# A change to a kernel

A Trainium2 kernel in raw Bass. Each change is traced through the code before it is run; then its result is given, and at the end why.

## The inputs

From the reference program:

~~~python
kernel_name = 'mk_audio_tower_d1_tok_audfeat512_r4_3da636'
_drawn_inputs = setup_inputs
def setup_inputs(seed: int=0):
    np.random.seed(seed)
    _w = jnp.asarray
    def _rec_inputs():
        import jax
        import jax.numpy as jnp
        _rk = jax.random.key(seed)
        x = -0.000392918 + 0.999932 * jax.random.normal(jax.random.fold_in(_rk, 1), (64, 125, 128), jnp.float32)
        return x
    x = _rec_inputs()
    def _L0_tok_setup():
        import jax, jax.numpy as jnp
        import numpy as np
        from jax import lax
        B, T, D = (32, 256, 128)
        UNITS, WINDOW = (128, 3)
        key = jax.random.key(seed)
        k1, k2 = jax.random.split(key)
        x = jax.random.normal(k1, (B, T, D), dtype=jnp.float32)
        kernel = jax.random.normal(k2, (WINDOW, D, UNITS * 3), dtype=jnp.float32) * 0.05
        return {'x': x, 'kernel': kernel}
    _L0_tok_all = _L0_tok_setup()
    _L0_tok_in = {k: v for k, v in _L0_tok_all.items() if k in ('kernel',)}
    del _L0_tok_all
    def _L0_attn_setup():
        import jax, jax.numpy as jnp
        import numpy as np
        BATCH, SEQ, CH, ORDER = (4, 2048, 128, 64)
        def _rtf_kernel(A, B, L):
            C = A.shape[0]
            a = jnp.concatenate([jnp.ones((C, 1), A.dtype), A], axis=-1)
            a_f = jnp.fft.rfft(a, n=L, axis=-1)
            b_f = jnp.fft.rfft(B, n=L, axis=-1)
            return jnp.fft.irfft(b_f / a_f, n=L, axis=-1)
        key = jax.random.key(seed)
        k1, k2, k3 = jax.random.split(key, 3)
        x = jax.random.normal(k1, (BATCH, SEQ, CH), dtype=jnp.float32)
        A = 0.01 * jax.random.normal(k2, (CH, ORDER), dtype=jnp.float32)
        B = 0.01 * jax.random.normal(k3, (CH, ORDER), dtype=jnp.float32)
        h0 = jnp.zeros((1,), dtype=jnp.float32)
        return {'x': x, 'A': A, 'B': B, 'h0': h0}
    _L0_attn_all = _L0_attn_setup()
    _L0_attn_in = {k: v for k, v in _L0_attn_all.items() if k in ('A', 'B', 'h0')}
    del _L0_attn_all
    def _L0_ffn_setup():
        import jax, jax.numpy as jnp
        import numpy as np
        TOP_K = 2
        key = jax.random.key(seed)
        k1, k2, k3, k4 = jax.random.split(key, 4)
        B, S, D, F, E = (4, 128, 128, 512, 16)
        hidden_states = jax.random.normal(k1, (B, S, D), dtype=jnp.float32)
        gate_weight = jax.random.normal(k2, (E, D), dtype=jnp.float32) * 0.02
        w1 = jax.random.normal(k3, (E, F, D), dtype=jnp.float32) * 0.02
        w2 = jax.random.normal(k4, (E, D, F), dtype=jnp.float32) * 0.02
        return {'hidden_states': hidden_states, 'gate_weight': gate_weight, 'w1': w1, 'w2': w2}
    _L0_ffn_all = _L0_ffn_setup()
    _L0_ffn_in = {k: v for k, v in _L0_ffn_all.items() if k in ('gate_weight', 'w1', 'w2')}
    del _L0_ffn_all
    return {'x': x, 'L0_tok_kernel': _L0_tok_in['kernel'], 'L0_attn_A': _L0_attn_in['A'], 'L0_attn_B': _L0_attn_in['B'], 'L0_attn_h0': _L0_attn_in['h0'], 'L0_ffn_gate_weight': _L0_ffn_in['gate_weight'], 'L0_ffn_w1': _L0_ffn_in['w1'], 'L0_ffn_w2': _L0_ffn_in['w2']}
def setup_inputs(seed=0):
    import zlib
    import numpy as np
    out = dict(_drawn_inputs(seed))
    spreads = {}
    factors = {'L0_attn_A': 5.213}
    for name, (base, spread) in spreads.items():
        noise = np.random.default_rng([zlib.crc32(name.encode()), seed]).standard_normal(out[name].shape)
        drawn = base * np.exp(spread * noise) if base else spread * noise
        out[name] = jnp.asarray(drawn.astype(out[name].dtype))
    for name, factor in factors.items():
        out[name] = (out[name] * factor).astype(out[name].dtype)
    return out
~~~

## The kernel

This version passes the check below. Parts that the changes do not touch are left out, as marked.

~~~python
from contextlib import ExitStack
import numpy as np
import concourse.bass as bass
from concourse import mybir
FP32 = mybir.dt.float32
BF16 = mybir.dt.bfloat16
I32 = mybir.dt.int32
ALU = mybir.AluOpType
ACT = mybir.ActivationFunctionType
AX = mybir.AxisListType
B, TIN, D = 64, 125, 128
WIN = 3
T = TIN - WIN + 1
ORDER = 64
NF = T // 2 + 1
E, FF = 16, 512
EPS = 1e-5
CB = 4
NCH = B // CB
CW = CB * T
XW = CB * TIN
XBUF = 4
CG = 8
NCG = D // CG
KROW = 256
HB = 8
NHB = B // HB
SLOT = 128
NTOK = B * T
NT = (2 * NTOK + E * (SLOT - 1)) // SLOT
GBUF = 6
assert NT % GBUF == 0 and NT <= 256
SPLIT = 112
EXPO = 32
NEG = -3.0e38
ARENA = 11128
def tables():
    n = np.arange(ORDER, dtype=np.float64)[:, None]
    k = np.arange(NF, dtype=np.float64)[None, :]
# ... lines 40 to 43 left out
    out = {
# ... lines 45 to 47 left out
        "rank": np.tile(E - np.arange(E)[None, :], (128, 1)),
    }
    return {k: v.astype(np.float32) for k, v in out.items()}
def build(nc, x, wconv, fa, fb, h0, gate, w1, w2, dft, idft, code, rank, out, kpad, table):
    ctx = ExitStack()
    def sb(name, shape, dt=FP32):
        return ctx.enter_context(nc.sbuf_tensor(name, shape, dt))
    def pb(name):
        return ctx.enter_context(nc.psum_tensor(name, [128, 512], FP32))
    def sem(name):
        return ctx.enter_context(nc.semaphore(name))
    with ctx:
        BIG = sb("BIG", [128, 2 * E * FF])
        hank = BIG[:, 0:D * T].rearrange("p (c t) -> p c t", c=D)
        esum = BIG[:, 0:E * FF]
        w2_sb = BIG[:, E * FF:2 * E * FF].rearrange("p (e f) -> p e f", e=E)
        w1T = sb("w1T", [128, E * FF])
        H = sb("H", [128, B, D])
        XN = sb("XN", [128, B, D])
        arena = sb("arena", [128, ARENA])
        used = [0]
        def carve(*dims, dt=FP32):
            n = int(np.prod(dims))
# ... lines 71 to 80 left out
            return part
        wk = carve(WIN, 3 * D)
        xin = carve(XBUF, CB, D)
        xT = carve(2, XW)
        w1in = carve(2, 4, D)
        zg = carve(2, CW)
        fg = carve(2, CW)
# ... lines 88 to 93 left out
        x2T = carve(2, 4, T)
        L = carve(B, E)
        LW = carve(B, E)
        OHS = carve(2, B, E)
        OH = [OHS[:, 0], OHS[:, 1]]
        cum = carve(E, B)
        tot = carve(E, B)
        G = carve(GBUF, D)
        maskb = carve(B * E, dt=BF16)
        ohl = carve(4, 128, dt=BF16)
        ohh = carve(4, NT + NT % 2, dt=BF16)
        posi = carve(3, 2 * B, dt=I32)
        hilo = carve(2, 2 * B)
        GT = carve(2, SLOT)
        st2 = carve(2, HB * 6).rearrange("p a (q n) -> p a q n", q=HB)
        small = carve(7, E)
        y = carve(2, E)
        S = OHS.rearrange("p a b e -> p (a b e)").rearrange("p (k f) -> p k f", k=4)
        RT = x2T.rearrange("p a b t -> p (a b) t")
        gl0 = gl[:, 0].rearrange("p c b -> p (c b)")
        gl1 = gl[:, 1].rearrange("p c b -> p (c b)")
# ... lines 115 to 122 left out
        eid = lw[0:1, 2 * NT:3 * NT].bitcast(I32)
# ... lines 124 to 136 left out
        kp = H[:, B - 2:B].rearrange("p a n -> p (a n)")
        abT = XN[0:ORDER, B - 3:B - 1]
        code_sb = sb("code_sb", [128, B])
# ... lines 140 to 142 left out
        mm2 = sb("mm2", [128, 2, 3, HB])
        ve2 = sb("ve2", [128, 2, HB])
        rs2 = sb("rs2", [128, 2, HB])
        trib = sb("trib", [128, 128], BF16)
        oneb = sb("oneb", [128, 128], BF16)
        smi = sb("smi", [128, 2, E], I32)
        iotb = sb("iotb", [128, NT], BF16)
# ... lines 150 to 152 left out
        P = [pb(f"P{n}") for n in range(8)]
        PG, PX, PH, PR, PW = P[0:3], P[3], P[4], P[5:7], P[7]
        const_in = sem("const_in")
        wk_in = sem("wk_in")
        ab_in = sem("ab_in")
        x_in = [sem(f"x_in{n}") for n in range(XBUF)]
        w1_in = [sem(f"w1_in{n}") for n in range(2)]
        w2_in = sem("w2_in")
        kpad_out = sem("kpad_out")
        hank_in = sem("hank_in")
        table_out = sem("table_out")
        zero_out = sem("zero_out")
        out_done = sem("out_done")
        pool_const = sem("pool_const")
        pool_step = sem("pool_step")
        ident_ok = sem("ident_ok")
        x_transposed = sem("x_transposed")
        xT_ready = sem("xT_ready")
        gate_mm = sem("gate_mm")
        gate_act = sem("gate_act")
        w1_transposed = sem("w1_transposed")
# ... lines 174 to 185 left out
        filt_step = sem("filt_step")
        conv_mm = sem("conv_mm")
# ... lines 188 to 190 left out
        ve2_ready = sem("ve2_ready")
        rstd2 = sem("rstd2")
        xn2_ready = sem("xn2_ready")
        x2_transposed = sem("x2_transposed")
        x2T_ready = sem("x2T_ready")
        logits_mm = sem("logits_mm")
        route_step = sem("route_step")
        mask_ready = sem("mask_ready")
        prefix_mm = sem("prefix_mm")
        diff_ready = sem("diff_ready")
        wgt_ready = sem("wgt_ready")
        onehot = sem("onehot")
        code_mm = sem("code_mm")
        idx_ready = sem("idx_ready")
        eid_ready = sem("eid_ready")
        esum_clear = sem("esum_clear")
# ... lines 207 to 219 left out
        xr = x.rearrange("(n b) t d -> n t b d", b=CB)
        w1r = w1.rearrange("e (q p) d -> e p q d", p=128)
        FILT_EV, FILT_LAST = 4, 12
        block = ctx.enter_context(nc.Block())
        @block.sync
        def _(sp):
            sp.dma_start(xin[0:TIN, 0], xr[0]).then_inc(x_in[0], 16)
# ... lines 227 to 239 left out
            for c in range(2, NCH):
                sp.wait_ge(w1_transposed, c - 1)
                sp.dma_start(w1in[:, c % 2], w1r[c]).then_inc(w1_in[c % 2], 16)
                if c + 2 < NCH and c + 2 >= XBUF:
                    sp.wait_ge(x_transposed, c + 3 - XBUF)
                    sp.dma_start(xin[0:TIN, (c + 2) % XBUF], xr[c + 2]).then_inc(x_in[(c + 2) % XBUF], 16)
                if c == 2:
                    sp.wait_ge(filt_step, FILT_LAST)
                    sp.dma_start(kpad, kp[:]).then_inc(kpad_out, 16)
                    sp.wait_ge(kpad_out, 16)
                    sp.dma_start(hank, bass.AP(kpad.tensor, 0, [[1, 128], [KROW, D], [1, T]])).then_inc(hank_in, 16)
            sp.wait_ge(conv_mm, NCG)
            sp.dma_start(w2_sb, w2.rearrange("e d f -> d e f")).then_inc(w2_in, 16)
            tv = table[1:, :].rearrange("(b t) d -> t b d", t=T)
            for g in range(NHB):
                sp.wait_ge(xn2_ready, g + 1)
                for lo, hi in ((0, SPLIT), (SPLIT, T)):
                    sp.dma_start(tv[lo:hi, g * HB:(g + 1) * HB], XN[lo:hi, g * HB:(g + 1) * HB]).then_inc(table_out, 16)
            sp.wait_ge(esum_clear, 1)
            sp.dma_start(table[0:1, :], esum[0:1, 0:D]).then_inc(zero_out, 16)
            ov = out.rearrange("b t d -> t b d")
            for g in range(NHB):
# ... lines 262 to 266 left out
        def _(pool):
# ... lines 268 to 304 left out
            for g in range(NHB):
                pool.wait_ge(ve2_ready, g + 1)
                if g >= 2:
                    pool.wait_ge(xn2_ready, g - 1)
                nc.gpsimd.tensor_tensor(rs2[0:T, g % 2], ve2[0:T, g % 2], mhalf[0:T], ALU.pow).then_inc(rstd2, 1)
            pool.wait_ge(idx_ready, 1)
            pool.wait_ge(table_out, 2 * NHB * 16)
            pool.wait_ge(zero_out, 16)
            for n in range(NT):
# ... lines 314 to 320 left out
        def _(pe):
            def x_transposes(c, k, nth):
                pe.wait_ge(x_in[k], 16 * (nth + 1))
                if not (isinstance(c, int) and c == 0):
                    pe.wait_ge(xT_ready, c)
                for q in range(CB):
                    mm = nc.tensor.transpose(PX[:, q * TIN:(q + 1) * TIN], xin[0:TIN, k, q], ident[0:TIN, 0:TIN])
                mm.then_inc(x_transposed, 1)
            def gates(c, k, first):
                pe.wait_ge(xT_ready, c + 1)
                xv = xT[:, k].rearrange("p (b t) -> p b t", b=CB)
                for g in range(3):
                    if not first:
                        pe.wait_ge(gate_act, 3 * c - 3 + g + 1)
                    for w in range(WIN):
                        mm = nc.tensor.matmul(PG[g][:, 0:CW], wk[:, w, g * D:(g + 1) * D], xv[:, :, w:w + T],
                                              start=(w == 0), stop=(w == WIN - 1))
                    mm.then_inc(gate_mm, 1)
            def h_transposes(c, k, first, second):
                pe.wait_ge(h_ready, c + 1)
# ... lines 341 to 350 left out
            def w1_transposes(e, k, nth, first):
                pe.wait_ge(w1_in[k], 16 * (nth + 1))
                if not first:
                    pe.wait_ge(w1T_ready, e)
                for q in range(4):
                    mm = nc.tensor.transpose(PW[:, q * 128:(q + 1) * 128], w1in[:, k, q], ident[:])
                mm.then_inc(w1_transposed, 1)
# ... lines 358 to 370 left out
            mm = nc.tensor.transpose(PW[:, 256:256 + E], gate_in[:], ident[0:E, 0:E])
            mm.then_inc(filt_mm, 1)
            x_transposes(1, 1, 0)
            pe.wait_ge(wk_in, 16)
            gates(0, 0, True)
            pe.wait_ge(filt_ev, 1)
            for n, which in enumerate((1, 1, 0, 0)):
# ... lines 378 to 405 left out
                w1_transposes(c - 1, (c - 1) % 2, (c - 1) // 2, False)
            h_transposes(NCH - 1, (NCH - 1) % 2, False, False)
            w1_transposes(NCH - 1, (NCH - 1) % 2, (NCH - 1) // 2, False)
            pe.wait_ge(hank_in, 16)
            pe.wait_ge(xn1_ready, NCH)
            for g in range(NCG):
                if g >= 3:
                    pe.wait_ge(gelu_done, g - 2)
                for j in range(CG):
                    c = g * CG + j
                    mm = nc.tensor.matmul(PG[g % 3][0:T, j * B:(j + 1) * B], hank[0:T, c, :], XN[0:T, :, c],
                                          start=True, stop=True)
                mm.then_inc(conv_mm, 1)
            for n in range(2 * NHB):
                pe.wait_ge(xn2_ready, n // 2 + 1)
                if n >= 2:
                    pe.wait_ge(x2T_ready, n - 1)
                for q in range(4):
                    mm = nc.tensor.transpose(PR[n % 2][:, q * T:(q + 1) * T], XN[0:T, 4 * n + q], ident[0:T, 0:T])
# ... lines 425 to 432 left out
                mm = nc.tensor.matmul(P[2 + h][0:128, :], oneb[0:T, :], maskb[0:T, h * 512:(h + 1) * 512],
                                      start=True, stop=True)
            mm.then_inc(prefix_mm, 1)
            pe.wait_ge(onehot, 1)
            pe.wait_ge(route_step, 1)
            for n in range(2 * B):
                pe.wait_ge(onehot, n + 1)
                mm = nc.tensor.matmul(P[4][:, 0:NT], ohl[0:T, n % 4], ohh[0:T, n % 4, 0:NT], start=(n == 0), stop=(n == 2 * B - 1))
                mm.then_inc(code_mm, 1)
            pe.wait_ge(R_ready, 1)
            for g in range(NHB):
# ... lines 444 to 448 left out
            def g_transpose(n, k, nth):
                pe.wait_ge(gathered[k], 16 * (nth + 1))
                if not (isinstance(n, int) and n < 2):
                    pe.wait_ge(GT_ready, n - 1)
                nc.tensor.transpose(P[4 + k % 2][:, 0:SLOT], G[:, k], ident[:]).then_inc(g_transposed, 1)
            def expert(n, k, first):
                e = pe.value_load(eid[0:1, bass.ds(n, 1)], min_val=0, max_val=E - 1)
                pe.wait_ge(GT_ready, n + 1)
                if not first:
                    pe.wait_ge(silu_done, n - 3)
                nc.tensor.matmul(P[k % 4][:, :], GT[:, k % 2], w1T[:, bass.ds(e * FF, FF)],
                                 start=True, stop=True).then_inc(expert_mm, 1)
            pe.wait_ge(idx_ready, 1)
            pe.wait_ge(tail_ev, NHB)
            pe.wait_ge(eid_ready, 1)
            for n in range(12):
                g_transpose(n, n % GBUF, n // GBUF)
                if n >= 1:
                    expert(n - 1, n - 1, n - 1 < 4)
            with pe.Fori(1, NT // 12) as i:
                for k in range(12):
                    g_transpose(i * 12 + k, k % GBUF, i * 2 + k // GBUF)
                    expert(i * 12 + (k - 1), (k - 1) % 12, False)
            for n in range(NT // 12 * 12, NT):
                g_transpose(n, n % GBUF, n // GBUF)
                expert(n - 1, (n - 1) % 12, False)
            expert(NT - 1, (NT - 1) % 12, False)
            pe.wait_ge(esum_step, NT)
            for e in range(E):
                if e >= 4:
# ... lines 479 to 493 left out
        def _(act):
            def gate_acts(c, k, first):
                for g, (dst, func) in enumerate(((zg, ACT.Tanh), (fg, ACT.Sigmoid), (og, ACT.Sigmoid))):
                    act.wait_ge(gate_mm, 3 * c + g + 1)
                    if not first and g == 0:
                        act.wait_ge(h_ready, c - 1)
                        act.wait_ge(hR_ready, c - 1)
                    nc.scalar.activation(dst[:, k], PG[g][:, 0:CW], func).then_inc(gate_act, 1)
            def copy_xT(c, k, first):
                act.wait_ge(x_transposed, c + 1)
                if not first:
                    act.wait_ge(gate_mm, 3 * c - 3)
                nc.scalar.copy(xT[:, k], PX[:, 0:XW]).then_inc(xT_ready, 1)
            def copy_H(c):
                act.wait_ge(h_transposed, c + 1)
                nc.scalar.copy(H[0:T, bass.ds(c * CB, CB)].rearrange("p b c -> p (b c)") if not isinstance(c, int)
                               else H[0:T, c * CB:(c + 1) * CB].rearrange("p b c -> p (b c)"),
                               PH[0:T, :]).then_inc(H_ready, 1)
            def copy_w1T(e):
                act.wait_ge(w1_transposed, e + 1)
                nc.scalar.copy(w1T[:, bass.ds(e * FF, FF)] if not isinstance(e, int) else w1T[:, e * FF:(e + 1) * FF],
                               PW[:, :]).then_inc(w1T_ready, 1)
# ... lines 516 to 522 left out
            gate_acts(1, 1, True)
            copy_H(0)
            copy_w1T(0)
            for c in range(2, 4):
                copy_xT(c + 1, (c + 1) % 2, False)
                gate_acts(c, c % 2, False)
                copy_H(c - 1)
                copy_w1T(c - 1)
            with act.Fori(1, NCH // 4 - 1) as i:
                for k in range(4):
                    c = i * 4 + k
                    copy_xT(c + 1, (k + 1) % 2, False)
# ... lines 535 to 549 left out
                nc.scalar.activation(gl[0:T, g % 2].rearrange("p c b -> p (c b)"), PG[g % 3][0:T, :],
                                     ACT.Gelu_apprx_tanh).then_inc(gelu_done, 1)
            for n in range(2 * NHB):
                act.wait_ge(x2_transposed, n + 1)
                if n >= 2:
                    act.wait_ge(logits_mm, n - 1)
                nc.scalar.copy(x2T[:, n % 2].rearrange("p b t -> p (b t)"), PR[n % 2][:, 0:4 * T]).then_inc(x2T_ready, 1)
            act.wait_ge(diff_ready, 1)
            nc.scalar.activation(wgt[0:T, 1], wgt[0:T, 0], ACT.Sigmoid)
            nc.scalar.activation(wgt[0:T, 2], wgt[0:T, 0], ACT.Sigmoid, scale=-1.0).then_inc(wgt_ready, 1)
            for g in range(NHB):
                act.wait_ge(tail_mm, g + 1)
                nc.scalar.copy(RT[:, g, 0:T], P[6 + g % 2][:, 0:T]).then_inc(tail_ev, 1)
            def copy_GT(n, k, first):
                act.wait_ge(g_transposed, n + 1)
                if not first:
                    act.wait_ge(expert_mm, n - 1)
                nc.scalar.copy(GT[:, k % 2], P[4 + k % 2][:, 0:SLOT]).then_inc(GT_ready, 1)
            def silu(n, k, first):
                act.wait_ge(expert_mm, n + 1)
                if not first:
                    act.wait_ge(esum_step, n - 3)
                nc.scalar.activation(S[:, k % 4], P[k % 4][:, :], ACT.Silu).then_inc(silu_done, 1)
# ... lines 573 to 577 left out
                for k in range(12):
                    copy_GT(i * 12 + k, k, False)
                    silu(i * 12 + (k - 2), (k - 2) % 12, False)
            for n in range(NT // 12 * 12, NT):
                copy_GT(n, n, False)
                silu(n - 2, (n - 2) % 12, False)
            for n in range(NT - 2, NT):
# ... lines 585 to 592 left out
        def _(dve):
# ... lines 594 to 619 left out
            def stats(c, k):
                dve.wait_ge(h_transposed, c + 1)
                for q in range(CB):
                    a = v.bn_stats(st1[0:T, k, q], PR[k][0:T, q * D:(q + 1) * D])
                a.then_inc(bn1, 1)
                dve.wait_ge(bn1, 4 * c + 1)
                moments(st1[0:T, k], mm1[0:T, k], ve1[0:T, k], bn1, 4 * c + 1, ve1_ready)
            def norm(c, k):
                dve.wait_ge(rstd1, c + 1)
                for q in range(CB):
                    at = c * CB + q
                    dst = XN[0:T, at] if isinstance(at, int) else XN[0:T, bass.ds(at, 1)].rearrange("p a c -> p (a c)")
                    a = v.tensor_scalar(dst, PR[k][0:T, q * D:(q + 1) * D], mm1[0:T, k, 0, q:q + 1], rs1[0:T, k, q:q + 1],
                                        ALU.subtract, ALU.mult)
                a.then_inc(xn1_ready, 1)
            cell(0, 0)
            steps = [0]
            def fstep(ins):
                steps[0] += 1
                ins.then_inc(filt_step, 1)
                dve.wait_ge(filt_step, steps[0])
# ... lines 641 to 663 left out
            assert steps[0] + 1 == FILT_LAST, steps[0]
            stats(0, 0)
            for c in range(2, 4):
                cell(c, c % 2)
                stats(c - 1, (c - 1) % 2)
                norm(c - 2, c % 2)
            with dve.Fori(1, NCH // 4) as i:
                for k in range(4):
                    c = i * 4 + k
                    cell(c, k % 2)
                    stats(c - 1, (k + 1) % 2)
                    norm(c - 2, k % 2)
            stats(NCH - 1, (NCH - 1) % 2)
            norm(NCH - 2, NCH % 2)
            norm(NCH - 1, (NCH - 1) % 2)
            dve.wait_ge(H_ready, NCH)
# ... lines 680 to 685 left out
            dve.wait_ge(H_added, NCG)
            def norm2(g):
                dve.wait_ge(rstd2, g + 1)
                for q in range(HB):
                    b = g * HB + q
                    a = v.tensor_scalar(XN[0:T, b], H[0:T, b], mm2[0:T, g % 2, 0, q:q + 1], rs2[0:T, g % 2, q:q + 1],
                                        ALU.subtract, ALU.mult)
                a.then_inc(xn2_ready, 1)
# ... lines 694 to 703 left out
            def step(ins):
                rs[0] += 1
                ins.then_inc(route_step, 1)
                dve.wait_ge(route_step, rs[0])
            v.memset(esum[:, :], 0.0).then_inc(esum_clear, 1)
            dve.wait_ge(logits_mm, 2 * NHB)
            dve.wait_ge(const_in, 32)
            for h in range(2):
                a = v.tensor_copy(L[0:T, h * 32:(h + 1) * 32].rearrange("p b e -> p (b e)"), P[h][0:T, :])
            step(a)
            def per_b(n):
                return mx[0:T, n].unsqueeze(2).to_broadcast([T, B, E])
            rk = rank_sb[0:T].unsqueeze(1).to_broadcast([T, B, E])
# ... lines 717 to 760 left out
            step(v.tensor_copy(posi[0:T, 0], pos[0:T]))
            v.tensor_scalar(posi[0:T, 1], posi[0:T, 0], 7, None, ALU.arith_shift_right)
            step(v.tensor_scalar(posi[0:T, 2], posi[0:T, 0], SLOT - 1, None, ALU.bitwise_and))
            step(v.tensor_copy(hilo[0:T], posi[0:T, 1:3]))
            dve.wait_ge(pool_const, 2)
            for n in range(2 * B):
                if n >= 4:
                    dve.wait_ge(code_mm, n - 3)
                v.tensor_scalar(ohl[0:T, n % 4], iotb[0:T, 0:128], hilo[0:T, 1, n:n + 1], None, ALU.is_equal)
                v.tensor_scalar(ohh[0:T, n % 4, 0:NT], iotb[0:T], hilo[0:T, 0, n:n + 1], code_sb[0:T, n % B:n % B + 1],
                                ALU.is_equal, ALU.mult).then_inc(onehot, 1)
            dve.wait_ge(code_mm, 2 * B)
            step(v.tensor_scalar(idx[:], P[4][:, 0:NT].bitcast(I32), 16, None, ALU.arith_shift_right))
# ... lines 774 to 787 left out
            v.tensor_tensor(L[0:T], OH[0][0:T], OH[1][0:T], ALU.add).then_inc(R_ready, 1)
            step(v.tensor_scalar(small[:, 5], small[:, 1], 1.0, None, ALU.max))
            step(v.reciprocal(small[:, 6], small[:, 5]))
            dve.wait_ge(esum_clear, 1)
            dve.wait_ge(eid_ready, 1)
            def accumulate(n, k, first):
                e = dve.value_load(eid[0:1, bass.ds(n, 1)], min_val=0, max_val=E - 1)
                dve.wait_ge(silu_done, n + 1)
                if not first:
                    dve.wait_ge(esum_step, n)
                at = esum[:, bass.ds(e * FF, FF)]
                v.tensor_tensor(at, at, S[:, k % 4], ALU.add).then_inc(esum_step, 1)
            for n in range(12):
                accumulate(n, n, n == 0)
            with dve.Fori(1, NT // 12) as i:
                for k in range(12):
                    accumulate(i * 12 + k, k, False)
            for n in range(NT // 12 * 12, NT):
                accumulate(n, n, False)
            dve.wait_ge(w2_in, 16)
            for e in range(E):
                dve.wait_ge(hsum_mm, e + 1)
# ... lines 810 to 819 left out
_INS = ["x", "L0_tok_kernel", "L0_attn_A", "L0_attn_B", "L0_attn_h0", "L0_ffn_gate_weight", "L0_ffn_w1", "L0_ffn_w2"]
def kernel(**inputs):
# ... lines 822 to 831 left out
    for name, a in arrays.items():
        args.append(nc.dram_tensor(name, a.shape, _mybir.dt.from_np(a.dtype), kind="ExternalInput").ap())
    args.append(nc.dram_tensor("out", (B, T, D), FP32, kind="ExternalOutput").ap())
    args.append(nc.dram_tensor("kpad", (D, KROW), FP32, kind="Internal").ap())
    args.append(nc.dram_tensor("table", (NTOK + 1, D), FP32, kind="Internal").ap())
# ... lines 837 to 839 left out
~~~

## The check

Each version is built for the chip and then run in the instruction-level simulator with its race detector on. The run must end, and the outputs must be finite and agree with the reference within bounds. A version can fail by a data race, a semaphore race, a deadlock, NaN or inf, wrong values, a read of memory that it has not written, or a refusal by the build. The simulator fills memory that was never written with NaN and refuses most reads of bytes that still belong to an earlier tile.

## Change 1, to the kernel above

~~~diff
--- before.py
+++ after.py
@@ -3,6 +3,7 @@
 import concourse.bass as bass
 from concourse import mybir
 FP32 = mybir.dt.float32
+FP32R = mybir.dt.float32r
 BF16 = mybir.dt.bfloat16
 I32 = mybir.dt.int32
 ALU = mybir.AluOpType
@@ -19,21 +20,27 @@
 NCH = B // CB
 CW = CB * T
 XW = CB * TIN
+NV = XW - WIN + 1
 XBUF = 4
 CG = 8
 NCG = D // CG
+HQ = D // 4
 KROW = 256
 HB = 8
 NHB = B // HB
+ACT_NORM = 5
 SLOT = 128
 NTOK = B * T
 NT = (2 * NTOK + E * (SLOT - 1)) // SLOT
+UNROLL = 12
 GBUF = 6
+OBUF = 8
+ON_ACT, ON_POOL = (1, 3, 5, 7), (2, 4, 6)
 assert NT % GBUF == 0 and NT <= 256
 SPLIT = 112
 EXPO = 32
 NEG = -3.0e38
-ARENA = 11128
+ARENA = 10128
 def tables():
     n = np.arange(ORDER, dtype=np.float64)[:, None]
     k = np.arange(NF, dtype=np.float64)[None, :]
@@ -57,13 +64,18 @@
     def sem(name):
         return ctx.enter_context(nc.semaphore(name))
     with ctx:
-        BIG = sb("BIG", [128, 2 * E * FF])
-        hank = BIG[:, 0:D * T].rearrange("p (c t) -> p c t", c=D)
+        BIG = sb("BIG", [128, 3 * E * FF // 2])
+        hank = BIG[:, 0:3 * HQ * T].rearrange("p (q c t) -> p q c t", q=3, c=HQ)
         esum = BIG[:, 0:E * FF]
-        w2_sb = BIG[:, E * FF:2 * E * FF].rearrange("p (e f) -> p e f", e=E)
         w1T = sb("w1T", [128, E * FF])
         H = sb("H", [128, B, D])
         XN = sb("XN", [128, B, D])
+        XC = XN[:].rearrange("p b c -> p (b c)").rearrange("p (c b) -> p c b", c=D)
+        w2_sb = XN[:].rearrange("p b c -> p (b c)").rearrange("p (e f) -> p e f", e=E)
+        wh = sb("wh", [128, WIN, 3 * D], FP32R)
+        wl = sb("wl", [128, WIN, 3 * D], FP32R)
+        xh = sb("xh", [128, 2, XW], FP32R)
+        xl = sb("xl", [128, 2, XW], FP32R)
         arena = sb("arena", [128, ARENA])
         used = [0]
         def carve(*dims, dt=FP32):
@@ -81,7 +93,6 @@
             return part
         wk = carve(WIN, 3 * D)
         xin = carve(XBUF, CB, D)
-        xT = carve(2, XW)
         w1in = carve(2, 4, D)
         zg = carve(2, CW)
         fg = carve(2, CW)
@@ -94,20 +105,26 @@
         x2T = carve(2, 4, T)
         L = carve(B, E)
         LW = carve(B, E)
-        OHS = carve(2, B, E)
-        OH = [OHS[:, 0], OHS[:, 1]]
         cum = carve(E, B)
         tot = carve(E, B)
         G = carve(GBUF, D)
-        maskb = carve(B * E, dt=BF16)
-        ohl = carve(4, 128, dt=BF16)
-        ohh = carve(4, NT + NT % 2, dt=BF16)
         posi = carve(3, 2 * B, dt=I32)
         hilo = carve(2, 2 * B)
+        nlo = carve(2 * B)
         GT = carve(2, SLOT)
         st2 = carve(2, HB * 6).rearrange("p a (q n) -> p a q n", q=HB)
         small = carve(7, E)
         y = carve(2, E)
+        at = E * FF
+        OHS = BIG[:, at:at + 2 * B * E].rearrange("p (k b e) -> p k b e", k=2, b=B)
+        OH = [OHS[:, 0], OHS[:, 1]]
+        at += 2 * B * E
+        maskb = BIG[:, at:at + B * E // 2].bitcast(BF16)
+        at += B * E // 2
+        ohl = BIG[:, at:at + OBUF * 64].bitcast(BF16).rearrange("p (k n) -> p k n", k=OBUF)
+        at += OBUF * 64
+        ohh = BIG[:, at:at + OBUF * (NT // 2)].bitcast(BF16).rearrange("p (k n) -> p k n", k=OBUF)
+        ohq = BIG[:, at + OBUF * (NT // 2):at + OBUF * (NT // 2) + 128].bitcast(BF16).rearrange("p (k n) -> p k n", k=2)
         S = OHS.rearrange("p a b e -> p (a b e)").rearrange("p (k f) -> p k f", k=4)
         RT = x2T.rearrange("p a b t -> p (a b) t")
         gl0 = gl[:, 0].rearrange("p c b -> p (c b)")
@@ -143,6 +160,7 @@
         mm2 = sb("mm2", [128, 2, 3, HB])
         ve2 = sb("ve2", [128, 2, HB])
         rs2 = sb("rs2", [128, 2, HB])
+        nmr = sb("nmr", [128, 2, HB])
         trib = sb("trib", [128, 128], BF16)
         oneb = sb("oneb", [128, 128], BF16)
         smi = sb("smi", [128, 2, E], I32)
@@ -159,7 +177,7 @@
         w1_in = [sem(f"w1_in{n}") for n in range(2)]
         w2_in = sem("w2_in")
         kpad_out = sem("kpad_out")
-        hank_in = sem("hank_in")
+        hank_in = [sem(f"hank_in{n}") for n in range(4)]
         table_out = sem("table_out")
         zero_out = sem("zero_out")
         out_done = sem("out_done")
@@ -167,7 +185,9 @@
         pool_step = sem("pool_step")
         ident_ok = sem("ident_ok")
         x_transposed = sem("x_transposed")
-        xT_ready = sem("xT_ready")
+        xh_ready = sem("xh_ready")
+        xl_ready = sem("xl_ready")
+        wsplit = sem("wsplit")
         gate_mm = sem("gate_mm")
         gate_act = sem("gate_act")
         w1_transposed = sem("w1_transposed")
@@ -191,6 +211,8 @@
         ve2_ready = sem("ve2_ready")
         rstd2 = sem("rstd2")
         xn2_ready = sem("xn2_ready")
+        nmr_ready = sem("nmr_ready")
+        xn2_act = sem("xn2_act")
         x2_transposed = sem("x2_transposed")
         x2T_ready = sem("x2T_ready")
         logits_mm = sem("logits_mm")
@@ -199,7 +221,12 @@
         prefix_mm = sem("prefix_mm")
         diff_ready = sem("diff_ready")
         wgt_ready = sem("wgt_ready")
+        hilo_ready = sem("hilo_ready")
         onehot = sem("onehot")
+        onehot_act = sem("onehot_act")
+        onehot_pool = sem("onehot_pool")
+        act_square = sem("act_square")
+        L_ready = sem("L_ready")
         code_mm = sem("code_mm")
         idx_ready = sem("idx_ready")
         eid_ready = sem("eid_ready")
@@ -220,6 +247,10 @@
         xr = x.rearrange("(n b) t d -> n t b d", b=CB)
         w1r = w1.rearrange("e (q p) d -> e p q d", p=128)
         FILT_EV, FILT_LAST = 4, 12
+        def share(n, mine):
+            return sum(m % OBUF in mine for m in range(n))
+        def hankel(q):
+            return bass.AP(kpad.tensor, q * HQ * KROW, [[1, 128], [KROW, HQ], [1, T]])
         block = ctx.enter_context(nc.Block())
         @block.sync
         def _(sp):
@@ -243,19 +274,17 @@
                 if c + 2 < NCH and c + 2 >= XBUF:
                     sp.wait_ge(x_transposed, c + 3 - XBUF)
                     sp.dma_start(xin[0:TIN, (c + 2) % XBUF], xr[c + 2]).then_inc(x_in[(c + 2) % XBUF], 16)
-                if c == 2:
-                    sp.wait_ge(filt_step, FILT_LAST)
-                    sp.dma_start(kpad, kp[:]).then_inc(kpad_out, 16)
-                    sp.wait_ge(kpad_out, 16)
-                    sp.dma_start(hank, bass.AP(kpad.tensor, 0, [[1, 128], [KROW, D], [1, T]])).then_inc(hank_in, 16)
-            sp.wait_ge(conv_mm, NCG)
-            sp.dma_start(w2_sb, w2.rearrange("e d f -> d e f")).then_inc(w2_in, 16)
+            sp.wait_ge(conv_mm, HQ // CG)
+            sp.dma_start(hank[:, 0], hankel(3)).then_inc(hank_in[3], 16)
             tv = table[1:, :].rearrange("(b t) d -> t b d", t=T)
             for g in range(NHB):
                 sp.wait_ge(xn2_ready, g + 1)
+                sp.wait_ge(xn2_act, g + 1)
                 for lo, hi in ((0, SPLIT), (SPLIT, T)):
                     sp.dma_start(tv[lo:hi, g * HB:(g + 1) * HB], XN[lo:hi, g * HB:(g + 1) * HB]).then_inc(table_out, 16)
-            sp.wait_ge(esum_clear, 1)
+            sp.wait_ge(table_out, 2 * NHB * 16)
+            sp.dma_start(w2_sb, w2.rearrange("e d f -> d e f")).then_inc(w2_in, 16)
+            sp.wait_ge(esum_clear, NHB)
             sp.dma_start(table[0:1, :], esum[0:1, 0:D]).then_inc(zero_out, 16)
             ov = out.rearrange("b t d -> t b d")
             for g in range(NHB):
@@ -306,7 +335,16 @@
                 pool.wait_ge(ve2_ready, g + 1)
                 if g >= 2:
                     pool.wait_ge(xn2_ready, g - 1)
+                    pool.wait_ge(xn2_act, g - 1)
                 nc.gpsimd.tensor_tensor(rs2[0:T, g % 2], ve2[0:T, g % 2], mhalf[0:T], ALU.pow).then_inc(rstd2, 1)
+                pool.memset(esum[:, g * E * FF // NHB:(g + 1) * E * FF // NHB], 0.0).then_inc(esum_clear, 1)
+            pool.wait_ge(hilo_ready, 1)
+            for n in range(2 * B):
+                if n % OBUF in ON_POOL:
+                    if n >= OBUF:
+                        pool.wait_ge(code_mm, n - OBUF + 1)
+                    nc.gpsimd.tensor_scalar(ohl[0:T, n % OBUF], iotb[0:T, 0:128], hilo[0:T, 1, n:n + 1], None,
+                                            ALU.is_equal).then_inc(onehot_pool, 1)
             pool.wait_ge(idx_ready, 1)
             pool.wait_ge(table_out, 2 * NHB * 16)
             pool.wait_ge(zero_out, 16)
@@ -322,19 +360,21 @@
             def x_transposes(c, k, nth):
                 pe.wait_ge(x_in[k], 16 * (nth + 1))
                 if not (isinstance(c, int) and c == 0):
-                    pe.wait_ge(xT_ready, c)
+                    pe.wait_ge(xl_ready, c)
                 for q in range(CB):
                     mm = nc.tensor.transpose(PX[:, q * TIN:(q + 1) * TIN], xin[0:TIN, k, q], ident[0:TIN, 0:TIN])
                 mm.then_inc(x_transposed, 1)
             def gates(c, k, first):
-                pe.wait_ge(xT_ready, c + 1)
-                xv = xT[:, k].rearrange("p (b t) -> p b t", b=CB)
+                pe.wait_ge(xl_ready, c + 1)
                 for g in range(3):
                     if not first:
                         pe.wait_ge(gate_act, 3 * c - 3 + g + 1)
+                    at, left = slice(g * D, (g + 1) * D), 3 * WIN
                     for w in range(WIN):
-                        mm = nc.tensor.matmul(PG[g][:, 0:CW], wk[:, w, g * D:(g + 1) * D], xv[:, :, w:w + T],
-                                              start=(w == 0), stop=(w == WIN - 1))
+                        for wpart, xpart in ((wh, xh), (wh, xl), (wl, xh)):
+                            left -= 1
+                            mm = nc.tensor.matmul(PG[g][:, 0:NV], wpart[:, w, at], xpart[:, k, w:w + NV],
+                                                  start=(left == 3 * WIN - 1), stop=(left == 0))
                     mm.then_inc(gate_mm, 1)
             def h_transposes(c, k, first, second):
                 pe.wait_ge(h_ready, c + 1)
@@ -371,7 +411,7 @@
             mm = nc.tensor.transpose(PW[:, 256:256 + E], gate_in[:], ident[0:E, 0:E])
             mm.then_inc(filt_mm, 1)
             x_transposes(1, 1, 0)
-            pe.wait_ge(wk_in, 16)
+            pe.wait_ge(wsplit, 2)
             gates(0, 0, True)
             pe.wait_ge(filt_ev, 1)
             for n, which in enumerate((1, 1, 0, 0)):
@@ -406,18 +446,20 @@
                 w1_transposes(c - 1, (c - 1) % 2, (c - 1) // 2, False)
             h_transposes(NCH - 1, (NCH - 1) % 2, False, False)
             w1_transposes(NCH - 1, (NCH - 1) % 2, (NCH - 1) // 2, False)
-            pe.wait_ge(hank_in, 16)
             pe.wait_ge(xn1_ready, NCH)
             for g in range(NCG):
+                if g % (HQ // CG) == 0:
+                    pe.wait_ge(hank_in[g * CG // HQ], 16)
                 if g >= 3:
                     pe.wait_ge(gelu_done, g - 2)
                 for j in range(CG):
                     c = g * CG + j
-                    mm = nc.tensor.matmul(PG[g % 3][0:T, j * B:(j + 1) * B], hank[0:T, c, :], XN[0:T, :, c],
+                    mm = nc.tensor.matmul(PG[g % 3][0:T, j * B:(j + 1) * B], hank[0:T, c // HQ % 3, c % HQ], XC[0:T, c],
                                           start=True, stop=True)
                 mm.then_inc(conv_mm, 1)
             for n in range(2 * NHB):
                 pe.wait_ge(xn2_ready, n // 2 + 1)
+                pe.wait_ge(xn2_act, n // 2 + 1)
                 if n >= 2:
                     pe.wait_ge(x2T_ready, n - 1)
                 for q in range(4):
@@ -433,11 +475,13 @@
                 mm = nc.tensor.matmul(P[2 + h][0:128, :], oneb[0:T, :], maskb[0:T, h * 512:(h + 1) * 512],
                                       start=True, stop=True)
             mm.then_inc(prefix_mm, 1)
-            pe.wait_ge(onehot, 1)
-            pe.wait_ge(route_step, 1)
             for n in range(2 * B):
                 pe.wait_ge(onehot, n + 1)
-                mm = nc.tensor.matmul(P[4][:, 0:NT], ohl[0:T, n % 4], ohh[0:T, n % 4, 0:NT], start=(n == 0), stop=(n == 2 * B - 1))
+                if n % OBUF in ON_ACT:
+                    pe.wait_ge(onehot_act, share(n, ON_ACT) + 1)
+                if n % OBUF in ON_POOL:
+                    pe.wait_ge(onehot_pool, share(n, ON_POOL) + 1)
+                mm = nc.tensor.matmul(P[4][:, 0:NT], ohl[0:T, n % OBUF], ohh[0:T, n % OBUF, 0:NT], start=(n == 0), stop=(n == 2 * B - 1))
                 mm.then_inc(code_mm, 1)
             pe.wait_ge(R_ready, 1)
             for g in range(NHB):
@@ -451,28 +495,36 @@
                 if not (isinstance(n, int) and n < 2):
                     pe.wait_ge(GT_ready, n - 1)
                 nc.tensor.transpose(P[4 + k % 2][:, 0:SLOT], G[:, k], ident[:]).then_inc(g_transposed, 1)
-            def expert(n, k, first):
-                e = pe.value_load(eid[0:1, bass.ds(n, 1)], min_val=0, max_val=E - 1)
+            regs = [pe.alloc_register(f"pe_expert{k}") for k in range(UNROLL)]
+            def experts_of(n):
+                pe.load(regs, eid[0:1, bass.ds(n, UNROLL)])
+            def expert(n, k, reg, first):
+                e = pe.snap(regs[reg], min_val=0, max_val=E - 1)
                 pe.wait_ge(GT_ready, n + 1)
                 if not first:
                     pe.wait_ge(silu_done, n - 3)
                 nc.tensor.matmul(P[k % 4][:, :], GT[:, k % 2], w1T[:, bass.ds(e * FF, FF)],
                                  start=True, stop=True).then_inc(expert_mm, 1)
-            pe.wait_ge(idx_ready, 1)
             pe.wait_ge(tail_ev, NHB)
             pe.wait_ge(eid_ready, 1)
-            for n in range(12):
+            experts_of(0)
+            g_transpose(0, 0, 0)
+            for n in range(1, UNROLL + 1):
                 g_transpose(n, n % GBUF, n // GBUF)
-                if n >= 1:
-                    expert(n - 1, n - 1, n - 1 < 4)
-            with pe.Fori(1, NT // 12) as i:
-                for k in range(12):
-                    g_transpose(i * 12 + k, k % GBUF, i * 2 + k // GBUF)
-                    expert(i * 12 + (k - 1), (k - 1) % 12, False)
-            for n in range(NT // 12 * 12, NT):
-                g_transpose(n, n % GBUF, n // GBUF)
-                expert(n - 1, (n - 1) % 12, False)
-            expert(NT - 1, (NT - 1) % 12, False)
+                expert(n - 1, n - 1, n - 1, n - 1 < 4)
+            with pe.Fori(1, NT // UNROLL) as i:
+                experts_of(i * UNROLL)
+                for k in range(UNROLL - 1):
+                    g_transpose(i * UNROLL + (k + 1), (k + 1) % GBUF, i * (UNROLL // GBUF) + (k + 1) // GBUF)
+                    expert(i * UNROLL + k, k, k, False)
+                g_transpose(i * UNROLL + UNROLL, 0, i * (UNROLL // GBUF) + UNROLL // GBUF)
+                expert(i * UNROLL + (UNROLL - 1), UNROLL - 1, UNROLL - 1, False)
+            rest = NT // UNROLL * UNROLL
+            pe.load(regs[0:NT - rest], eid[0:1, rest:NT])
+            for n in range(rest, NT):
+                if n + 1 < NT:
+                    g_transpose(n + 1, (n + 1) % GBUF, (n + 1) // GBUF)
+                expert(n, n % UNROLL, n - rest, False)
             pe.wait_ge(esum_step, NT)
             for e in range(E):
                 if e >= 4:
@@ -498,12 +550,13 @@
                     if not first and g == 0:
                         act.wait_ge(h_ready, c - 1)
                         act.wait_ge(hR_ready, c - 1)
-                    nc.scalar.activation(dst[:, k], PG[g][:, 0:CW], func).then_inc(gate_act, 1)
+                    src = PG[g][:, 0:XW].rearrange("p (b t) -> p b t", b=CB)[:, :, 0:T]
+                    nc.scalar.activation(dst[:, k].rearrange("p (b t) -> p b t", b=CB), src, func).then_inc(gate_act, 1)
             def copy_xT(c, k, first):
                 act.wait_ge(x_transposed, c + 1)
                 if not first:
                     act.wait_ge(gate_mm, 3 * c - 3)
-                nc.scalar.copy(xT[:, k], PX[:, 0:XW]).then_inc(xT_ready, 1)
+                nc.scalar.copy(xh[:, k], PX[:, 0:XW]).then_inc(xh_ready, 1)
             def copy_H(c):
                 act.wait_ge(h_transposed, c + 1)
                 nc.scalar.copy(H[0:T, bass.ds(c * CB, CB)].rearrange("p b c -> p (b c)") if not isinstance(c, int)
@@ -523,11 +576,17 @@
             gate_acts(1, 1, True)
             copy_H(0)
             copy_w1T(0)
+            act.wait_ge(filt_step, FILT_LAST)
+            act.dma_start(kpad, kp[:]).then_inc(kpad_out, 16)
             for c in range(2, 4):
                 copy_xT(c + 1, (c + 1) % 2, False)
                 gate_acts(c, c % 2, False)
                 copy_H(c - 1)
                 copy_w1T(c - 1)
+                if c == 2:
+                    act.wait_ge(kpad_out, 16)
+                    for q in range(3):
+                        act.dma_start(hank[:, q], hankel(q)).then_inc(hank_in[q], 16)
             with act.Fori(1, NCH // 4 - 1) as i:
                 for k in range(4):
                     c = i * 4 + k
@@ -550,13 +609,36 @@
                 nc.scalar.activation(gl[0:T, g % 2].rearrange("p c b -> p (c b)"), PG[g % 3][0:T, :],
                                      ACT.Gelu_apprx_tanh).then_inc(gelu_done, 1)
             for n in range(2 * NHB):
+                if n % 2 == 0:
+                    g = n // 2
+                    act.wait_ge(nmr_ready, g + 1)
+                    for q in range(ACT_NORM, HB):
+                        a = nc.scalar.activation(XN[0:T, g * HB + q], H[0:T, g * HB + q], ACT.Identity,
+                                                 bias=nmr[0:T, g % 2, q:q + 1], scale=rs2[0:T, g % 2, q:q + 1])
+                    a.then_inc(xn2_act, 1)
                 act.wait_ge(x2_transposed, n + 1)
                 if n >= 2:
                     act.wait_ge(logits_mm, n - 1)
                 nc.scalar.copy(x2T[:, n % 2].rearrange("p b t -> p (b t)"), PR[n % 2][:, 0:4 * T]).then_inc(x2T_ready, 1)
+            for h in range(2):
+                act.wait_ge(logits_mm, (h + 1) * NHB)
+                nc.scalar.copy(L[0:T, h * 32:(h + 1) * 32].rearrange("p b e -> p (b e)"), P[h][0:T, :]).then_inc(L_ready, 1)
             act.wait_ge(diff_ready, 1)
             nc.scalar.activation(wgt[0:T, 1], wgt[0:T, 0], ACT.Sigmoid)
             nc.scalar.activation(wgt[0:T, 2], wgt[0:T, 0], ACT.Sigmoid, scale=-1.0).then_inc(wgt_ready, 1)
+            act.wait_ge(hilo_ready, 1)
+            for n in range(2 * B):
+                if n % OBUF in ON_ACT:
+                    m = share(n, ON_ACT)
+                    if m >= 2:
+                        act.wait_ge(onehot_act, m - 1)
+                    nc.scalar.activation(ohq[0:T, m % 2], iotb[0:T, 0:128], ACT.Square,
+                                         bias=nlo[0:T, n:n + 1]).then_inc(act_square, 1)
+                    if n >= OBUF:
+                        act.wait_ge(code_mm, n - OBUF + 1)
+                    act.wait_ge(act_square, m + 1)
+                    nc.scalar.activation(ohl[0:T, n % OBUF], ohq[0:T, m % 2], ACT.Relu, bias=1.0,
+                                         scale=-1.0).then_inc(onehot_act, 1)
             for g in range(NHB):
                 act.wait_ge(tail_mm, g + 1)
                 nc.scalar.copy(RT[:, g, 0:T], P[6 + g % 2][:, 0:T]).then_inc(tail_ev, 1)
@@ -578,7 +660,7 @@
                 for k in range(12):
                     copy_GT(i * 12 + k, k, False)
                     silu(i * 12 + (k - 2), (k - 2) % 12, False)
-            for n in range(NT // 12 * 12, NT):
+            for n in range(NT // UNROLL * UNROLL, NT):
                 copy_GT(n, n, False)
                 silu(n - 2, (n - 2) % 12, False)
             for n in range(NT - 2, NT):
@@ -628,11 +710,21 @@
                 dve.wait_ge(rstd1, c + 1)
                 for q in range(CB):
                     at = c * CB + q
-                    dst = XN[0:T, at] if isinstance(at, int) else XN[0:T, bass.ds(at, 1)].rearrange("p a c -> p (a c)")
+                    dst = XC[0:T, :, at] if isinstance(at, int) else XC[0:T, :, bass.ds(at, 1)].rearrange("p c a -> p (c a)")
                     a = v.tensor_scalar(dst, PR[k][0:T, q * D:(q + 1) * D], mm1[0:T, k, 0, q:q + 1], rs1[0:T, k, q:q + 1],
                                         ALU.subtract, ALU.mult)
                 a.then_inc(xn1_ready, 1)
+            def low_part(c, k):
+                dve.wait_ge(xh_ready, c + 1)
+                v.tensor_tensor(xl[:, k], PX[:, 0:XW], xh[:, k].bitcast(FP32), ALU.subtract).then_inc(xl_ready, 1)
+            dve.wait_ge(wk_in, 16)
+            v.tensor_copy(wh[:], wk[:]).then_inc(wsplit, 1)
+            dve.wait_ge(wsplit, 1)
+            v.tensor_tensor(wl[:], wk[:], wh[:].bitcast(FP32), ALU.subtract).then_inc(wsplit, 1)
+            low_part(0, 0)
+            low_part(1, 1)
             cell(0, 0)
+            low_part(2, 0)
             steps = [0]
             def fstep(ins):
                 steps[0] += 1
@@ -664,15 +756,23 @@
             assert steps[0] + 1 == FILT_LAST, steps[0]
             stats(0, 0)
             for c in range(2, 4):
+                low_part(c + 1, (c + 1) % 2)
                 cell(c, c % 2)
                 stats(c - 1, (c - 1) % 2)
                 norm(c - 2, c % 2)
-            with dve.Fori(1, NCH // 4) as i:
+            with dve.Fori(1, NCH // 4 - 1) as i:
                 for k in range(4):
                     c = i * 4 + k
+                    low_part(c + 1, (k + 1) % 2)
                     cell(c, k % 2)
                     stats(c - 1, (k + 1) % 2)
                     norm(c - 2, k % 2)
+            for c in range(NCH - 4, NCH):
+                if c + 1 < NCH:
+                    low_part(c + 1, (c + 1) % 2)
+                cell(c, c % 2)
+                stats(c - 1, (c - 1) % 2)
+                norm(c - 2, c % 2)
             stats(NCH - 1, (NCH - 1) % 2)
             norm(NCH - 2, NCH % 2)
             norm(NCH - 1, (NCH - 1) % 2)
@@ -686,7 +786,11 @@
             dve.wait_ge(H_added, NCG)
             def norm2(g):
                 dve.wait_ge(rstd2, g + 1)
-                for q in range(HB):
+                if g >= 2:
+                    dve.wait_ge(xn2_act, g - 1)
+                v.scalar_tensor_tensor(out=nmr[0:T, g % 2], in0=mm2[0:T, g % 2, 0], scalar=-1.0, in1=rs2[0:T, g % 2],
+                                       op0=ALU.mult, op1=ALU.mult).then_inc(nmr_ready, 1)
+                for q in range(ACT_NORM):
                     b = g * HB + q
                     a = v.tensor_scalar(XN[0:T, b], H[0:T, b], mm2[0:T, g % 2, 0, q:q + 1], rs2[0:T, g % 2, q:q + 1],
                                         ALU.subtract, ALU.mult)
@@ -705,12 +809,8 @@
                 rs[0] += 1
                 ins.then_inc(route_step, 1)
                 dve.wait_ge(route_step, rs[0])
-            v.memset(esum[:, :], 0.0).then_inc(esum_clear, 1)
-            dve.wait_ge(logits_mm, 2 * NHB)
+            dve.wait_ge(L_ready, 2)
             dve.wait_ge(const_in, 32)
-            for h in range(2):
-                a = v.tensor_copy(L[0:T, h * 32:(h + 1) * 32].rearrange("p b e -> p (b e)"), P[h][0:T, :])
-            step(a)
             def per_b(n):
                 return mx[0:T, n].unsqueeze(2).to_broadcast([T, B, E])
             rk = rank_sb[0:T].unsqueeze(1).to_broadcast([T, B, E])
@@ -761,13 +861,16 @@
             step(v.tensor_copy(posi[0:T, 0], pos[0:T]))
             v.tensor_scalar(posi[0:T, 1], posi[0:T, 0], 7, None, ALU.arith_shift_right)
             step(v.tensor_scalar(posi[0:T, 2], posi[0:T, 0], SLOT - 1, None, ALU.bitwise_and))
-            step(v.tensor_copy(hilo[0:T], posi[0:T, 1:3]))
+            v.tensor_scalar(nlo[0:T], posi[0:T, 2], -1.0, None, ALU.mult)
+            v.tensor_copy(hilo[0:T], posi[0:T, 1:3]).then_inc(hilo_ready, 1)
+            dve.wait_ge(hilo_ready, 1)
             dve.wait_ge(pool_const, 2)
             for n in range(2 * B):
-                if n >= 4:
-                    dve.wait_ge(code_mm, n - 3)
-                v.tensor_scalar(ohl[0:T, n % 4], iotb[0:T, 0:128], hilo[0:T, 1, n:n + 1], None, ALU.is_equal)
-                v.tensor_scalar(ohh[0:T, n % 4, 0:NT], iotb[0:T], hilo[0:T, 0, n:n + 1], code_sb[0:T, n % B:n % B + 1],
+                if n >= OBUF:
+                    dve.wait_ge(code_mm, n - OBUF + 1)
+                if n % OBUF not in ON_ACT + ON_POOL:
+                    v.tensor_scalar(ohl[0:T, n % OBUF], iotb[0:T, 0:128], hilo[0:T, 1, n:n + 1], None, ALU.is_equal)
+                v.tensor_scalar(ohh[0:T, n % OBUF, 0:NT], iotb[0:T], hilo[0:T, 0, n:n + 1], code_sb[0:T, n % B:n % B + 1],
                                 ALU.is_equal, ALU.mult).then_inc(onehot, 1)
             dve.wait_ge(code_mm, 2 * B)
             step(v.tensor_scalar(idx[:], P[4][:, 0:NT].bitcast(I32), 16, None, ALU.arith_shift_right))
@@ -788,22 +891,27 @@
             v.tensor_tensor(L[0:T], OH[0][0:T], OH[1][0:T], ALU.add).then_inc(R_ready, 1)
             step(v.tensor_scalar(small[:, 5], small[:, 1], 1.0, None, ALU.max))
             step(v.reciprocal(small[:, 6], small[:, 5]))
-            dve.wait_ge(esum_clear, 1)
+            dve.wait_ge(esum_clear, NHB)
             dve.wait_ge(eid_ready, 1)
-            def accumulate(n, k, first):
-                e = dve.value_load(eid[0:1, bass.ds(n, 1)], min_val=0, max_val=E - 1)
+            regs = [dve.alloc_register(f"dve_expert{k}") for k in range(UNROLL)]
+            def accumulate(n, k, reg, first):
+                e = dve.snap(regs[reg], min_val=0, max_val=E - 1)
                 dve.wait_ge(silu_done, n + 1)
                 if not first:
                     dve.wait_ge(esum_step, n)
                 at = esum[:, bass.ds(e * FF, FF)]
                 v.tensor_tensor(at, at, S[:, k % 4], ALU.add).then_inc(esum_step, 1)
-            for n in range(12):
-                accumulate(n, n, n == 0)
-            with dve.Fori(1, NT // 12) as i:
-                for k in range(12):
-                    accumulate(i * 12 + k, k, False)
-            for n in range(NT // 12 * 12, NT):
-                accumulate(n, n, False)
+            dve.load(regs, eid[0:1, 0:UNROLL])
+            for n in range(UNROLL):
+                accumulate(n, n, n, n == 0)
+            with dve.Fori(1, NT // UNROLL) as i:
+                dve.load(regs, eid[0:1, bass.ds(i * UNROLL, UNROLL)])
+                for k in range(UNROLL):
+                    accumulate(i * UNROLL + k, k, k, False)
+            rest = NT // UNROLL * UNROLL
+            dve.load(regs[0:NT - rest], eid[0:1, rest:NT])
+            for n in range(rest, NT):
+                accumulate(n, n, n - rest, False)
             dve.wait_ge(w2_in, 16)
             for e in range(E):
                 dve.wait_ge(hsum_mm, e + 1)
~~~

### Trace

1. The diff, in order.
- Constants: `NV = 498`, `HQ = 32`, `ACT_NORM = 5`, `UNROLL = 12`, `OBUF = 8`, `ARENA` 11128 to 10128.
- `BIG` shrinks to 12288 words; `hank` gets three quarter slots; `XC` and `w2_sb` become views of `XN`; `wh`, `wl`, `xh`, `xl` are new float32r tensors.
- `OHS`, `maskb`, `ohl`, `ohh` move to `BIG` above word 8192; `ohq`, `nlo` and `nmr` are new.
- Semaphores: `hank_in` becomes four; `xT_ready` is replaced by `xh_ready` and `xl_ready`; `wsplit`, `nmr_ready`, `xn2_act`, `hilo_ready`, `onehot_act`, `onehot_pool`, `act_square`, `L_ready` are new.
- SP: kpad and three Hankel loads move to ACT; the fourth quarter and the `w2_sb` load are re-gated.
- Pool: clears `esum` in eighths and builds some `ohl` slots.
- PE: nine gate matmuls per bank, quartered Hankel, expert ids in registers.
- ACT: `xh`, part of norm2, `L`, some one-hots.
- DVE: `low_part`, strided `norm`, `nmr`, eight-slot one-hots, batched expert loads.

2. Space. `BIG` loses 16384 bytes, the arena 4000; the float32r tensors add 2*4608 + 2*4000 = 17216 and `nmr` 64. The net is 3104 bytes less than the passing kernel. Inside `BIG`, NT = 17776 // 128 = 138: OHS 8192..10240, maskb to 10752, ohl to 11264, ohh (8*69 = 552) to 11816, ohq to 11944, below 12288. `hank` ends at 3*32*123 = 11808. `carve` is left out, so the arena's inner sum is not formed.

3. Gates. `xpart[:, k, w:w + NV]` with w = 2 ends at 500 = XW, so the read stays inside. The result has 498 columns, within one 512-word bank. The activation reads `[:, :, 0:T]` of a 4 by 125 view; its largest index is 375 + 122 = 497, which was written. The six cross-batch windows land at t = 123, 124 and are not read. `start` falls on the first of nine (left = 8) and `stop` on left = 0: one group per bank, first matmul clearing the bits.

4. The x split. Does anything touch PX while it is read? ACT copies to `xh`, increments `xh_ready`; DVE's `low_part` waits `xh_ready, c + 1`, reads PX and `xh`, increments `xl_ready`; PE's next `x_transposes(c)` waits `xl_ready, c`. ACT and DVE therefore take the bank in turn. For reuse, chunk 5 into slot 1 waits `gate_mm, 12`, the end of gates(3), which had waited `xl_ready, 4`. Chunk 2 waits `gate_mm, 3`. The weights: `wsplit` 1 precedes the subtraction and PE waits 2.

5. DVE loop: prologue `low_part` 0, 1, 2, then 3 and 4 in c = 2, 3; Fori i = 1, 2 covers c = 4..11 and makes 5..12; the tail covers 12..15 and makes 13, 14, 15. Each chunk is made once. `low_part(2, 0)` stands before the filter steps and needs PE's third x transposition and ACT's third copy; where these stand is left out, so no cycle can be shown.

6. Hankel. ACT waits `filt_step, FILT_LAST`, then kpad, then `kpad_out`, then loads slots 0..2. PE waits `hank_in[g * CG // HQ]` at g = 0, 4, 8, 12. Channels 96..127 map to slot 3 % 3 = 0; SP refills it after `conv_mm` 4, when channels 0..31 are read. The largest source column is 127 + 122 = 249, below 256.

7. `norm` now writes `XC[0:T, :, at]`, a strided column over all of XN, so chunk 0 already touches the words of `abT` (flat 7808..8064). `norm(0)` follows the filter steps in DVE's order, and those steps wait for `filt_step`; the unseen filter lines are not judged. Conv reads `XC[0:T, c]`, contiguous over 64 batches, after `xn1_ready, NCH`, which agrees.

8. norm2. DVE writes `nmr`, `nmr_ready` 1 for g = 0; ACT does q = 5, 6, 7 as scale*H + (-mean*rstd), then `xn2_act`. DVE waits `xn2_act, g - 1` before reusing `nmr`; Pool waits both `xn2_ready` and `xn2_act` at g - 1 before reusing `rs2`. Balanced. Pool's esum eighth at group g follows `ve2_ready`; whether that follows `H_added` rests on left-out lines.

9. The `w2_sb` load. It is now a view of all 8192 words of XN. Who still reads XN at that point? First, the table DMAs: SP waits `table_out, 2 * NHB * 16` = 256, all sixteen complete. Second, PE: `nc.tensor.transpose(PR[n % 2]..., XN[0:T, 4 * n + q], ...)` for n = 0..15. What orders these before `sp.dma_start(w2_sb, ...)`?

10. Follow the chain. SP's last waits up to the load are `conv_mm` 4, `xn2_ready` 8, `xn2_act` 8 and `table_out` 256. DVE's eighth `xn2_ready` does not come from PE's last transposes. ACT's eighth `xn2_act` is issued at n = 14, before that trip's `act.wait_ge(x2_transposed, n + 1)`; the latest such wait ACT has passed is at n = 13, for `x2_transposed` 14. So transposes n = 0..13 are ordered before the load. Trips n = 14 and 15 read batches 56..63, and themselves begin by waiting `xn2_ready` 8 and `xn2_act` 8, the very values that release SP.

11. Does `table_out` cover the rest? It is raised by DMAs that read the same rows; no PE instruction feeds them. PE's n = 15 also waits `x2T_ready, 14`, so it depends on ACT's copies. `x2_transposed` or `logits_mm` is never waited by SP before the load. In time the last table DMAs give PE about the 2 µs fixed cost that the Trainium skill's DMA page gives per transfer, which often suffices, but a delay is no semaphore. The words overlap: batches 56..63 are flat 7168..8191, which `w2_sb` writes as experts 14 and 15. In the old code `w2_sb` had its own half of BIG, so no wait was needed.

12. The remainder. One-hots: slot n % 8 is rewritten after `code_mm, n - 7`; PE waits `onehot`, and for slots 1, 3, 5, 7 and 2, 4, 6 the counts from `share`. ACT's relu(1 - (iota - lo)^2) gives exactly 1 on the match and 0 elsewhere, and `ohq` alternates under `act_square` and `onehot_act`. `nlo` precedes `hilo_ready` on the same queue.

13. Experts: PE's trips i = 1..10 reach g_transpose(132), rest = 132, six ids load for 132..137. Transpose n + 1 still precedes expert n. The dropped `idx_ready` wait is covered by `gathered`. `w2_in` still guards the last phase.

14. Weighing. The counts and the new float32r path close on printed lines. One access does not: the write of `w2_sb` over XN against PE's transposes at n = 14 and 15, with no semaphore path in either direction. It is unordered on every schedule, although the bytes may usually come out right. The forecast is a data race in SBUF, reported at the w2 load against the last x2 transposes.

Verdict before the run: it fails with a data race (chance of passing: 10 in 100).

### Result

The version failed with a data race.

~~~text
RaceCondition: Single-core race (core 0)
WRITE(XN) without proper synchronization with prior op READ(XN) which is PE instruction #934, but this WRITE is only synchronized with PE instructions through #929. The current op is SDMA packets on HWDGE queue of SP (qSPDynamicHW) engines 0,1,2,3,4,5,6,7,8,9,10,11,12,13,14,15 (#58 on engine 0).
Prior Instruction I-1959 :  PE Matmult wait:S[x2T_ready]>=13 out=[dt.float32@P5_set:[[512, 128], [1, 123]]] in=[dt.float32@ident_set:[[128, 123], [1, 123]], dt.float32@XN_set+7168:[[8192, 123], [1, 128]]] start_tensor_calc=True stop_tensor_calc=True is_transpose=True tile_size=(128, 128) tile_position=(0, 0) 
Current Instruction I-154 :  SP DMACopy wait:S[table_out]>=256 out=[dt.float32@XN_set:[[8192, 128], [512, 16], [1, 512]]] in=[dt.float32@in_L0_ffn_w2_set:[[512, 128], [65536, 16], [1, 512]]] queue=qSPDynamicHW mode=Copy oob_is_err=True cce_op=AluOpType.bypass single_packet=False ant_dge_precooked=True  update:S[w2_in]+=16
~~~

## Trying a fix

Steps 9 to 11 found this fault. The WRITE is SP's `w2_sb` load, released at `table_out` 256. The READ is PE #934, trip n = 14: `x2T_ready` 13, offset 7168 = 56 * 128. SP lacks the sixteenth `x2_transposed`, which covers trips 14 and 15.

~~~diff
--- before.py
+++ after.py
@@ -284,4 +284,5 @@
                     sp.dma_start(tv[lo:hi, g * HB:(g + 1) * HB], XN[lo:hi, g * HB:(g + 1) * HB]).then_inc(table_out, 16)
             sp.wait_ge(table_out, 2 * NHB * 16)
+            sp.wait_ge(x2_transposed, 2 * NHB)
             sp.dma_start(w2_sb, w2.rearrange("e d f -> d e f")).then_inc(w2_in, 16)
             sp.wait_ge(esum_clear, NHB)
~~~

ACT already waits for `x2_transposed` up to 16, so the count is reachable, and PE's last trip raises it after its four reads of XN. Those trips need only norm2, ACT's copies and likely the logits matmuls, none of which waits for `w2_in` or `zero_out`, so no cycle arises. No space is added. The remaining risk is a second fault hidden behind this race, in the BIG aliases or the float32r gates, or in left-out lines. Chance of passing: 79 in 100.

The patched version passed the check.

The run confirms that sixteen `x2_transposed` counts order PE's reads of `XN` before the load, for the simulator only, as the patched version was not run on a chip. It cures the fault. It gives up the overlap of the `w2_sb` load with trips 14 and 15. That PE raises the count after its four reads was a guess at a left-out line, and the pass bears it out.

## Why change 1 failed

The rule comes from the Trainium skill's overview: engines run in parallel and are ordered only through semaphores. A DMA may overwrite bytes only after every engine's compute reads of their old contents are ordered before it, by a semaphore wait or a chain of such waits, or, for the issuing engine's own compute reads, by an explicit drain.

Before the change `w2_sb` lay in `BIG`, apart from `XN`, and its load waited for `conv_mm`, `NCG`. In the changed code nothing orders trips 14 and 15 before the load on a chip either, so a late transpose would route on expert weights. The DMA's latency may often hide this; not run.

The trace in hindsight. The forecast was right, and steps 9 to 11 decided it. A sentence in step 11 is false: it says that in the old code `w2_sb` had its own half of `BIG`, so that no wait was needed. The old `hank` took words 0 to 15743 of `BIG` and so overlapped `w2_sb` from word 8192, which is why the old load waited for `conv_mm`, `NCG`; only a wait for the x2 transposes was not needed there. The verdict does not rest on it. Step 14 also goes too far where it says that the counts and the float32r path close on printed lines, since step 5 had left the early order of `low_part(2, 0)` open. Steps 2, 5, 7 and 8 stopped at left-out lines (`carve`, the early PE and ACT order, the filter lines, `H_added`). The pass of the patched version settles for the simulator that none of these breaks the check. The gap from PE #929 to #934 is not resolved by the printed text; step 10's limit of n = 13 follows from the code.

To carry over. When a DMA destination is moved onto a buffer that was in use earlier, list every engine's last reads of the old contents and find, for each, a count raised after those reads that the DMA waits for, directly or through another engine's wait. A count raised by other readers of the same rows does not by itself cover them.
